# A change to a kernel

A Trainium2 kernel in Tile. Each change is traced through the code before it is run; then its result is given, and at the end why.

## The inputs

From the reference program:

~~~python
kernel_name = 'mk_conv_preact_d2_conv_nchw256_38b39b'
~~~

The reference program's inputs, by name, type and shape:

~~~text
x: float32 [8, 256, 64, 64]
L0_conv_w_qkv: float32 [768, 256]
L0_conv_w_kg: float32 [36, 192]
L0_conv_b_kg: float32 [36]
L0_conv_alpha: float32 []
L0_conv_beta: float32 []
L0_conv_w_proj: float32 [256, 256]
L1_conv_w_off: float32 [27, 256, 3, 3]
L1_conv_b_off: float32 [27]
L1_conv_w: float32 [256, 256, 3, 3]
~~~

## The kernel

This version passes the check below.

~~~python
from contextlib import ExitStack
import numpy as np
import concourse.bass as bass
import concourse.tile as tile
from concourse import mybir
from concourse._compat import with_exitstack
F32 = mybir.dt.float32
I32 = mybir.dt.int32
AF = mybir.ActivationFunctionType
ALU = mybir.AluOpType
AX = mybir.AxisListType
PSUM = bass.MemoryType.PSUM
DRAM = bass.MemoryType.DRAM
P = 128
C = 256
NT = C // P
H = W = 64
L = H * W
WP = W + 2
R = 8
N = R * W
NB = N // P
NC = H // R
KK = 9
HEADS = 4
NOM = 27
ENTRIES = (H + 2) * WP + 1
ES = 2 * C
T = 8
KT = T + 2
NK = KT * KT
TC = W // T
NH = 2
GROUP = 8
EPS = 1e-5
SLOTS = NC * KK
BLOCKS = SLOTS * NB
SUM_AHEAD = 6
SCALE_AHEAD = SUM_AHEAD + 2
GATHERS = 10
LEAD = SUM_AHEAD + GATHERS
STEPS = 2 * SLOTS
STEPS_AHEAD = 12
STEPS_FIRST = 7 + 1
@with_exitstack
def preact_kernel(ctx: ExitStack, tc: tile.TileContext, a: dict, out: bass.AP):
    nc = tc.nc
    x = a["x"]
    B = x.shape[0]
    const = ctx.enter_context(tc.tile_pool(name="const", bufs=1))
    dram = ctx.enter_context(tc.tile_pool(name="dram", bufs=1, space=DRAM))
    image = const.tile([P, NT, L], F32, tag="x", name="x")
    kept = [dram.tile([P, NT, L], F32, tag=f"x1{i}", name=f"x1{i}") for i in range(2)]
    sources = x.rearrange("b (t p) l -> b p t l", p=P)
    def load_chunk(b, c, queue=nc.sync):
        s = slice(c * N, (c + 1) * N)
        queue.dma_start(image[:, :, s], sources[b][:, :, s])
    def const_tile(name, shape, queue=nc.scalar):
        t = const.tile(shape, F32, tag=name, name=name)
        queue.dma_start(t, a[name])
        return t
    for c in (0, 2, 4, 6, 7):
        load_chunk(0, c)
    gp = ctx.enter_context(tc.tile_pool(name="gp", bufs=GATHERS))
    w_qkv = [gp.tile([96, 4, C], F32, tag="g", name=f"w_qkv{i}") for i in range(2)]
    for i in range(2):
        nc.scalar.dma_start(w_qkv[i], a["w_qkv"][:, 4 * i : 4 * i + 4, :])
    w_kgT = gp.tile([96, 8, KK], F32, tag="g", name="w_kgT")
    nc.scalar.dma_start(w_kgT, a["w_kgT"])
    for c in (1, 3, 5):
        load_chunk(0, c, nc.scalar)
    alpha = const_tile("alpha", [P, 1])
    gmat = const_tile("gmat", [P, P])
    bkg = const_tile("bkg", [P, 1])
    w_qkvT = const_tile("w_qkvT", [P, NT, 3 * C])
    ident = const_tile("ident", [P, P])
    near_k = const_tile("near_k", [P, NK])
    spread = const_tile("spread", [P, NK], nc.sync)
    near = const_tile("near", [NK, T * T], nc.sync)
    turn_y = const_tile("turn_y", [P, 3, KK], nc.sync)
    turn_x = const_tile("turn_x", [P, 3, 3], nc.sync)
    beta = const_tile("beta", [P, 1], nc.sync)
    w_projT = const_tile("w_projT", [P, NT, C], nc.sync)
    w_off = const_tile("w_off", [P, NT, KK, 32], nc.sync)
    b_off = const_tile("b_off", [P, 1], nc.sync)
    base = const_tile("base", [P, NC * NB, 2 * KK], nc.sync)
    eps = const.tile([P, 1], F32, tag="eps", name="eps")
    nc.vector.memset(eps, EPS)
    one = const.tile([P, 1], F32, name="one")
    nc.vector.memset(one, 1.0)
    wts2 = []
    for i in range(2):
        t = const.tile([P, NB, HEADS, 32], F32, tag=f"wts{i}", name=f"wts{i}")
        nc.vector.memset(t, 0.0)
        wts2.append(t)
    xns = [const.tile([P, NT, R + 2, WP], F32, tag=f"xn{i}", name=f"xn{i}") for i in range(3)]
    for t in xns:
        nc.gpsimd.memset(t, 0.0)
    kt = const.tile([P, NT, R + 2, WP], F32, tag="k", name="k")
    vt = const.tile([P, NT, TC, KT, KT], F32, tag="v", name="v")
    nc.gpsimd.memset(kt, 0.0)
    nc.gpsimd.memset(vt, 0.0)
    w_effT = const.tile([P, NT, P // 2], F32, tag="w_effT", name="w_effT")
    nc.vector.memset(w_effT, 0.0)
    zero = gp.tile([P, 2 * ES], F32, tag="g", name="zero")
    nc.vector.memset(zero, 0.0)
    tables = []
    for i in range(min(2, B)):
        t = dram.tile([ENTRIES, ES], F32, tag=f"table{i}", name=f"table{i}")
        tables.append(t)
        nc.sync.dma_start(t[:WP], zero[:WP, :ES])
        nc.sync.dma_start(
            t[WP - 1 : WP - 1 + H * WP].rearrange("(r x) e -> r (x e)", x=WP)[:, : 2 * ES],
            zero[:H],
        )
        for o in range(H * WP, ENTRIES, P):
            n = min(P, ENTRIES - o)
            nc.sync.dma_start(t[o : o + n], zero[:n, :ES])
    w_conv = const_tile("w_conv", [P, NT, KK, C], nc.sync)
    p1 = ctx.enter_context(tc.tile_pool(name="p1", bufs=1))
    p2 = ctx.enter_context(tc.tile_pool(name="p2", bufs=2))
    wp = ctx.enter_context(tc.tile_pool(name="wp", bufs=4))
    ps_a = ctx.enter_context(tc.tile_pool(name="ps_a", bufs=4, space=PSUM))
    ps_t = ctx.enter_context(tc.tile_pool(name="ps_t", bufs=2, space=PSUM))
    ps_o = ctx.enter_context(tc.tile_pool(name="ps_o", bufs=NT, space=PSUM))
    def psum_a(name):
        return ps_a.tile([P, 512], F32, tag="a", name=name)
    class Norm:
        def __init__(self, stats, name):
            self.name = name
            self.mv = mv = p1.tile([P, NT, 2], F32, tag="mv", name=f"mv_{name}")
            for ct in range(NT):
                nc.vector.bn_aggr(mv[:, ct, :], stats[:, ct].rearrange("p c s -> p (c s)"))
        def means(self):
            mv, name = self.mv, self.name
            ps = psum_a(f"gn_{name}")
            nc.tensor.matmul(ps[:, 0:NT], gmat, mv[:, :, 0], start=True, stop=True)
            self.gn = gn = p2.tile([P, 3, NT], F32, tag="gn", name=f"gn_{name}")
            nc.vector.tensor_copy(gn[:, 0, :], ps[:, 0:NT])
            self.d = d = p1.tile([P, NT], F32, tag="gnd", name=f"gnd_{name}")
            nc.vector.tensor_sub(d, mv[:, :, 0], gn[:, 0, :])
            nc.vector.tensor_mul(d, d, d)
            nc.vector.tensor_add(d, d, mv[:, :, 1])
        def ready(self):
            gn, name = self.gn, self.name
            ps = psum_a(f"gv_{name}")
            nc.tensor.matmul(ps[:, 0:NT], gmat, self.d, start=True, stop=True)
            std = p1.tile([P, NT], F32, tag="gns", name=f"gns_{name}")
            nc.scalar.activation(std, ps[:, 0:NT], AF.Sqrt, bias=eps)
            nc.vector.reciprocal(gn[:, 1, :], std)
            nc.vector.scalar_tensor_tensor(
                gn[:, 2, :], gn[:, 0, :], -1.0, gn[:, 1, :], ALU.mult, ALU.mult
            )
            return gn
    def folded():
        ps = psum_a("eff")[:, : NT * HEADS * KK].rearrange(
            "p (c h k) -> p c h k", c=NT, h=HEADS
        )
        for ct in range(NT):
            for h in range(HEADS):
                for i in range(2):
                    nc.tensor.matmul(
                        ps[:, ct, h, :],
                        w_qkv[h // 2][:, 2 * (h % 2) + i, ct * P : (ct + 1) * P],
                        w_kgT[:, 2 * h + i, :],
                        start=(i == 0),
                        stop=(i == 1),
                    )
        return ps
    def fold(ps):
        for ct in range(NT):
            nc.vector.tensor_scalar(
                w_effT[:, ct, 0 : HEADS * KK],
                ps[:, ct].rearrange("p h k -> p (h k)"),
                alpha,
                None,
                ALU.mult,
            )
        nc.vector.tensor_scalar(bkg, bkg, alpha, None, ALU.mult)
    def normed(xt, gn, c, at, above=None, cts=range(NT)):
        xn = xns[at]
        lo, hi = max(0, R * c - 1), min(H, R * c + R + 1)
        if above is not None:
            kept = 2 if c + 1 < NC else 1
            lo += kept
            nc.vector.tensor_scalar(
                xn[:, :, 0:kept, 1 : W + 1],
                xns[above][:, :, R : R + kept, 1 : W + 1],
                one,
                None,
                ALU.mult,
            )
        if c == 0 and 0 in cts:
            nc.vector.memset(xn[:, :, 0, :], 0.0)
        if c == NC - 1 and 0 in cts:
            nc.vector.memset(xn[:, :, R + 1, :], 0.0)
        even = lo + (hi - lo) // 2 * 2
        for a, b in [(lo, even)] + [(even, hi)] * (even < hi):
            o = a - (R * c - 1)
            for ct in cts:
                nc.vector.tensor_scalar(
                    xn[:, ct, o : o + b - a, 1 : W + 1],
                    xt[:, ct, a * W : b * W].rearrange("p (r w) -> p r w", w=W),
                    gn[:, 0, ct : ct + 1],
                    gn[:, 1, ct : ct + 1],
                    ALU.subtract,
                    ALU.mult,
                )
        return xn
    def strided(t, step, n, offset, size):
        ap = [list(d) for d in t.ap]
        return bass.AP(
            tensor=t.tensor, offset=t.offset + offset, ap=[ap[0], [step, n], *ap[1:-1], [1, size]]
        )
    def window(t, ct, k):
        dy, dx = divmod(k, 3)
        if ct is None:
            return t[:, :, dy : dy + R, dx : dx + W]
        return t[:, ct, dy : dy + R, dx : dx + W]
    stats0: dict = {}
    norm0: dict = {}
    def first_stats(b, c):
        if c == 0:
            stats0[b] = p2.tile([P, NT, NC, 6], F32, tag="stats0", name=f"stats0_{b}")
        for ct in range(NT):
            nc.vector.bn_stats(
                stats0[b][:, ct, c, :], image[:, ct, c * N : (c + 1) * N]
            )
        if c == NC - 1:
            norm0[b] = Norm(stats0[b], f"0_{b}")
    class Attention:
        G = NB * HEADS
        def __init__(self, b, c, xn, stats):
            self.c, self.u, self.xn, self.stats = c, f"{b}_{c}", xn, stats
            self.xt, self.b = image, b
        def q(self, m):
            if m == 0:
                self.qt = p1.tile([P, NT, N], F32, tag="q", name=f"q_{self.u}")
            ps = psum_a(f"psq_{self.u}_{m}")
            for ct in range(NT):
                nc.tensor.matmul(
                    ps,
                    w_qkvT[:, ct, m * P : (m + 1) * P],
                    window(self.xn, ct, 4),
                    start=(ct == 0),
                    stop=(ct == NT - 1),
                )
            nc.scalar.copy(
                self.qt[:, m].rearrange("p (t y x) -> p y t x", y=T, x=T),
                ps.rearrange("p (y t x) -> p y t x", y=T, x=T),
            )
        def carry_k(self):
            if self.c + 1 < NC:
                nc.scalar.copy(kt[:, :, 0:2, :], kt[:, :, R : R + 2, :])
        def carry_v(self):
            if self.c + 1 < NC:
                nc.scalar.copy(
                    vt[:, :, :, 0:2, :].rearrange("p c t y x -> p (c t) (y x)"),
                    vt[:, :, :, R : R + 2, :].rearrange("p c t y x -> p (c t) (y x)"),
                )
        def keyed(self, which, m, to):
            for lo, hi in [(0, 2)] * (self.c == 0) + [(2, R + 2)]:
                ps = psum_a(f"ps{'qkv'[which]}_{self.u}_{lo}_{m}")
                o = which * C + m * P
                for ct in range(NT):
                    nc.tensor.matmul(
                        ps[:, : (hi - lo) * W],
                        w_qkvT[:, ct, o : o + P],
                        self.xn[:, ct, lo:hi, 1 : W + 1],
                        start=(ct == 0),
                        stop=(ct == NT - 1),
                    )
                to(lo, hi, ps[:, : (hi - lo) * W].rearrange("p (r w) -> p r w", w=W))
        def k(self, m):
            self.keyed(
                1, m, lambda lo, hi, ps: nc.scalar.copy(kt[:, m, lo:hi, 1 : W + 1], ps)
            )
        def v(self, m):
            def to(lo, hi, ps):
                nc.scalar.copy(
                    vt[:, m, 1 : TC - 1, lo:hi, :], strided(ps, T, TC - 2, T - 1, KT)
                )
                nc.scalar.copy(
                    strided(vt[:, m, 0, lo:hi, :], (TC - 1) * NK - 1, 2, 1, KT - 1),
                    strided(ps, W - KT + 1, 2, 0, KT - 1),
                )
            self.keyed(2, m, to)
        def products(self, jj):
            if jj == 0:
                self.qk = p1.tile([P, NB, NT, 2, NK], F32, tag="qk", name=f"qk_{self.u}")
            qk = self.qk
            self.both = both = [psum_a(f"qk_{self.u}_{jj}_{h}") for h in range(2)]
            for ct in range(NT):
                for j in range(2):
                    for t in range(2):
                        o = 2 * (2 * jj + j) + t
                        for h in range(2):
                            r = slice(64 * h, 64 * h + 64)
                            n = (2 * j + ct) * NK
                            nc.tensor.matmul(
                                both[h][64 * t : 64 * t + 64, n : n + NK],
                                self.qt[r, ct, o * T * T : (o + 1) * T * T],
                                kt[r, ct, :, T * o : T * o + KT],
                                start=True,
                                stop=True,
                            )
            o = 4 * (jj + 1) * T * T
            holds[:] = [self.qt[:, NT - 1, o - 1 : o]]
        def masked(self, jj):
            for h in range(2):
                nc.vector.tensor_mul(
                    self.qk[:, 2 * jj : 2 * jj + 2, :, h, :],
                    self.both[h][:, : 4 * NK].rearrange("p (j c k) -> p j c k", j=2, c=NT),
                    near_k.unsqueeze(1).unsqueeze(1).to_broadcast([P, 2, NT, NK]),
                )
        def logits_1(self):
            G = self.G
            qk = self.qk.rearrange("p j c h (y x) -> p (j c h y) x", x=KT)
            by = p1.tile([P, G * KT, 3], F32, tag="tw", name=f"by_{self.u}")
            nc.vector.tensor_reduce(
                by, qk[:, :, 0:9].rearrange("p g (a x) -> p g x a", x=3), AX.X, ALU.add
            )
            nc.vector.tensor_add(by[:, :, 0], by[:, :, 0], qk[:, :, 9])
            self.by = by.rearrange("p (g y) x -> p g (y x)", y=KT)
        def logits_2(self):
            G, by = self.G, self.by
            self.lt = lt = p1.tile([P, G, KK], F32, tag="lt", name=f"lt_{self.u}")
            nc.vector.tensor_reduce(
                lt, by[:, :, 0:27].rearrange("p g (a k) -> p g k a", k=KK), AX.X, ALU.add
            )
            nc.vector.tensor_add(lt[:, :, 0:3], lt[:, :, 0:3], by[:, :, 27:30])
        def generated(self):
            ps = psum_a(f"gen_{self.u}")
            for ct in range(NT):
                nc.tensor.matmul(
                    ps[64 * ct : 64 * ct + 64, :],
                    w_effT[:, ct],
                    window(self.xn, ct, 4),
                    start=True,
                    stop=True,
                )
            self.gs = gs = p1.tile([P, N], F32, tag="gs", name=f"gs_{self.u}")
            nc.scalar.activation(
                gs.rearrange("p (t y x) -> p y t x", y=T, x=T),
                ps.rearrange("p (y t x) -> p y t x", y=T, x=T),
                AF.Identity,
                bias=bkg,
            )
        def turned(self):
            ps = psum_a(f"gt_{self.u}")
            for j in range(NB):
                nc.tensor.transpose(
                    ps[:, j * P : (j + 1) * P], self.gs[:, j * P : (j + 1) * P], ident
                )
            self.gt = ps
        def summed(self):
            ps, n = self.gt, HEADS * KK
            self.kb = kb = p1.tile([P, self.G, KK], F32, tag="kb", name=f"kb_{self.u}")
            nc.vector.tensor_reduce(
                kb.rearrange("p (j h) k -> p j (h k)", j=NB),
                ps.rearrange("p (j c k) -> p j k c", j=NB, c=NT)[:, :, 0:n],
                AX.X,
                ALU.add,
            )
        def softmax_1(self):
            G, u, lt = self.G, self.u, self.lt
            mx = p1.tile([P, G], F32, tag="mx", name=f"mx_{u}")
            nc.vector.tensor_reduce(mx, lt, AX.X, ALU.max)
            nc.vector.tensor_sub(lt, lt, mx.unsqueeze(2).to_broadcast([P, G, KK]))
            nc.scalar.activation(lt, lt, AF.Exp)
        def softmax_2(self):
            G, e = self.G, self.lt
            sm = p1.tile([P, G], F32, tag="sm", name=f"sm_{self.u}")
            nc.vector.tensor_reduce(sm, e, AX.X, ALU.add)
            nc.vector.reciprocal(sm, sm)
            nc.vector.tensor_mul(e, e, sm.unsqueeze(2).to_broadcast([P, G, KK]))
        def twisted(self):
            G, kb, u = self.G, self.kb, self.u
            tw = p1.tile([P, G, 3, KK], F32, tag="tw", name=f"tw_{u}")
            nc.vector.tensor_mul(
                tw,
                kb.unsqueeze(2).to_broadcast([P, G, 3, KK]),
                turn_y.unsqueeze(1).to_broadcast([P, G, 3, KK]),
            )
            nc.vector.tensor_reduce(
                kb.rearrange("p g (a x) -> p g a x", a=3),
                tw.rearrange("p g a (y x) -> p g a x y", y=3),
                AX.X,
                ALU.add,
            )
            tw = p1.tile([P, G * 3, 3, 3], F32, tag="tw", name=f"tx_{u}")
            nc.vector.tensor_mul(
                tw,
                kb.rearrange("p g (a x) -> p (g a) x", a=3)
                .unsqueeze(2)
                .to_broadcast([P, G * 3, 3, 3]),
                turn_x.unsqueeze(1).to_broadcast([P, G * 3, 3, 3]),
            )
            nc.vector.tensor_reduce(
                kb.rearrange("p g (a c) -> p (g a) c", c=3), tw, AX.X, ALU.add
            )
        def softmax_3(self):
            nc.vector.scalar_tensor_tensor(
                wts2[self.c % 2].rearrange("p j h k -> p (j h) k")[:, :, 0:KK],
                self.lt,
                beta,
                self.kb,
                ALU.mult,
                ALU.add,
            )
        def weights(self):
            ps = psum_a(f"w_{self.u}")
            for j in range(NB):
                nc.tensor.transpose(
                    ps[:, j * P : (j + 1) * P],
                    wts2[self.c % 2][:, j].rearrange("p h k -> p (h k)"),
                    ident,
                )
            self.wsb = p1.tile([P, N], F32, tag="gs", name=f"wsb_{self.u}")
            nc.scalar.copy(self.wsb, ps)
        def spread_weights(self):
            self.wk = []
            for h in range(HEADS):
                ps = psum_a(f"wk_{self.u}_{h}")
                nc.tensor.matmul(
                    ps[:NK],
                    spread[32 * h : 32 * h + KK],
                    self.wsb[32 * h : 32 * h + KK],
                    start=True,
                    stop=True,
                )
                wk = p2.tile([NK, N], F32, tag="wk", name=f"wk_{self.u}_{h}", bufs=HEADS)
                nc.vector.tensor_mul(
                    wk.rearrange("p (t n) -> p t n", n=T * T),
                    ps[:NK].rearrange("p (t n) -> p t n", n=T * T),
                    near.unsqueeze(1).to_broadcast([NK, TC, T * T]),
                )
                self.wk.append(wk)
        def keys(self, i):
            self.vk = p1.tile([NK, TC // NH, C], F32, tag="vk", name=f"vk_{self.u}_{i}")
            for j in range(TC // NH // 2):
                ps = psum_a(f"vk_{self.u}_{i}_{j}")
                for t in range(2):
                    o = TC // NH * i + 2 * j + t
                    for ct in range(NT):
                        nc.tensor.transpose(
                            ps[:NK, t * C + ct * P : t * C + (ct + 1) * P],
                            vt[:, ct, o].rearrange("p y x -> p (y x)"),
                            ident,
                        )
                nc.scalar.copy(
                    self.vk[:, 2 * j : 2 * j + 2, :].rearrange("p t c -> p (t c)"), ps[:NK]
                )
        def weighted(self, i):
            n = N // NH
            if i == 0:
                self.acc = p1.tile([P, NT, N], F32, tag="q", name=f"acc_{self.u}")
            av = psum_a(f"av_{self.u}_{i}").rearrange("p (m n) -> p m n", m=NT)
            for g in range(2):
                for t in range(TC // NH):
                    for h in range(2):
                        o = 64 * (2 * g + h)
                        nc.tensor.matmul(
                            av[64 * h : 64 * h + 64, g, t * T * T : (t + 1) * T * T],
                            self.vk[:, t, o : o + 64],
                            self.wk[2 * g + h][:, i * n + t * T * T : i * n + (t + 1) * T * T],
                            start=True,
                            stop=True,
                        )
            nc.scalar.copy(self.acc[:, :, i * n : (i + 1) * n], av)
            holds[:] = [self.vk[:, TC // NH - 1, C - 1 : C]]
        def project(self, m):
            ps = psum_a(f"proj_{self.u}_{m}")
            for ct in range(NT):
                nc.tensor.matmul(
                    ps,
                    w_projT[:, ct, m * P : (m + 1) * P],
                    self.acc[:, ct].rearrange("p (t y x) -> p y t x", y=T, x=T),
                    start=(ct == 0),
                    stop=(ct == NT - 1),
                )
            return ps
        def add(self, m, ps):
            x1 = self.xt[:, m, self.c * N : (self.c + 1) * N]
            nc.vector.tensor_add(x1, ps, x1)
        def second_stats(self):
            for ct in range(NT):
                nc.vector.bn_stats(
                    self.stats[:, ct, self.c, :],
                    self.xt[:, ct, self.c * N : (self.c + 1) * N],
                )
            if self.b + 1 == B:
                return
            s = slice(self.c * N, (self.c + 1) * N)
            nc.sync.dma_start(kept[self.b % 2][:, :, s], self.xt[:, :, s])
    def attention(b):
        xt = image
        first, only = b == 0, b + 1 == B
        jobs, due[:] = due[:], []
        gn = norm0[b]
        gn.means()
        for job in jobs[:1]:
            job()
        stats = p2.tile([P, NT, NC, 6], F32, tag="stats", name=f"stats1_{b}")
        yield None
        gn = gn.ready()
        yield None
        xn = normed(xt, gn, 0, 2)
        for job in jobs[1:2]:
            job()
        yield None
        d = added = None
        for c in range(NC):
            if c != 1:
                a_ = Attention(b, c, xn, stats)
                a_.q(0)
                if c == 0:
                    for job in jobs[2:3]:
                        job()
                if added:
                    added.second_stats()
                if c in (2, 4, 5, 6, 7) or only and c > 2:
                    yield None
                    if c == 2:
                        for job in jobs[4:5]:
                            job()
                a_.q(1)
                yield None if c in (0, 2) else "quiet"
            else:
                a_ = follows
            ahead_of = c + 1 < NC
            at = 2 * (c % 2)
            a_.k(0)
            if ahead_of:
                xn = normed(xt, gn, c + 1, at, cts=(0,))
            yield None if ahead_of else "quiet"
            a_.k(1)
            if ahead_of:
                normed(xt, gn, c + 1, at, cts=(1,))
            yield None if ahead_of else "quiet"
            if d and not first:
                d.keys(0)
            a_.products(0)
            if c == 0:
                for job in jobs[3:4]:
                    job()
            yield None if c == 0 else "quiet"
            a_.generated()
            a_.masked(0)
            yield None
            a_.products(1)
            a_.turned()
            yield "quiet"
            if d:
                d.weighted(0)
            else:
                a_.v(0)
            a_.masked(1)
            a_.summed()
            yield None
            a_.logits_1()
            a_.carry_k()
            if d:
                d.keys(1)
                d.carry_v()
                yield None
                a_.v(0)
                a_.logits_2()
                a_.softmax_1()
                yield None
                d.weighted(1)
                a_.twisted()
            else:
                a_.v(1)
                a_.logits_2()
                yield None
                a_.softmax_1()
                a_.twisted()
                follows = Attention(b, 1, xn, stats)
                follows.q(0)
            yield None
            if d:
                a_.v(1)
            else:
                follows.q(1)
            a_.softmax_2()
            a_.softmax_3()
            yield None
            if d:
                d.add(0, d.project(0))
                yield None
            a_.weights()
            if only and c == 2:
                yield "quiet"
            if d:
                d.add(1, d.project(1))
                added = d
            yield None
            a_.spread_weights()
            if first:
                a_.keys(0)
            yield None
            d = a_
        if not first:
            d.keys(0)
        added.second_stats()
        yield None
        d.weighted(0)
        yield "quiet"
        d.keys(1)
        yield "quiet"
        d.weighted(1)
        yield "quiet"
        if not first:
            later[0]()
        yield "quiet"
        d.add(0, d.project(0))
        d.add(1, d.project(1))
        d.second_stats()
        gn = Norm(stats, f"1_{b}")
        yield None
        if not first:
            later[1]()
        yield "quiet"
        gn.means()
        yield None
        gn.ready()
        yield gn.gn
    def prepare(b, gn):
        xt = image
        entries = tables[b % 2][: (H + 2) * WP].rearrange("(r x) e -> r x e", x=WP)
        zs: dict = {}
        def flat(c):
            zs[c] = []
            for ct in range(NT):
                z = p2.tile([P, N], F32, tag="wk", name=f"z_{b}_{c}_{ct}", bufs=HEADS)
                nc.scalar.activation(
                    z.rearrange("p (i h w) -> p h i w", h=2, w=W),
                    xt[:, ct, c * N : (c + 1) * N].rearrange("p (h i w) -> p h i w", h=2, w=W),
                    AF.Identity,
                    scale=gn[:, 1, ct : ct + 1],
                    bias=gn[:, 2, ct : ct + 1],
                )
                zs[c].append(z)
        def to_table(c):
            z = zs.pop(c)
            tag = ("qk", "vk", "q")[c % 3]
            ts = p1.tile([P, R // 2, C], F32, tag=tag, name=f"ts_{b}_{c}")
            for i in range(0, R // 2, 2):
                ps = psum_a(f"ptab_{b}_{c}_{i}").rearrange("p (j e) -> p j e", j=2)
                for j in range(2):
                    for ct in range(NT):
                        nc.tensor.transpose(
                            ps[:, j, ct * P : (ct + 1) * P],
                            z[ct][:, (i + j) * P : (i + j + 1) * P],
                            ident,
                        )
                nc.scalar.copy(ts[:, i : i + 2, :], ps)
            y = R * c
            for h in range(2):
                t = ts[W * h : W * h + W]
                ap = [list(d) for d in t.ap]
                pairs = bass.AP(
                    tensor=t.tensor, offset=t.offset, ap=[ap[0], [C, R // 2 - 1], [1, 2 * C]]
                )
                o = y + 1 + R // 2 * h
                nc.sync.dma_start(
                    entries[o : o + R // 2 - 1, 1 : W + 1].rearrange("r x e -> x r e"), pairs
                )
            for r, e, i in [(y + R // 2, 0, R // 2 - 1), (y, C, 0)]:
                for h in range(2):
                    nc.sync.dma_start(
                        entries[r + R // 2 * h, 1 : W + 1, e : e + C],
                        ts[W * h : W * h + W, i, :],
                    )
        class Offsets:
            def __init__(self, c, xn):
                self.c, self.xn = c, xn
            def part(self, lo, hi):
                if lo == 0:
                    self.ps = psum_a(f"om_{b}_{self.c}")
                for n in range(lo, hi):
                    k, ct = divmod(n, NT)
                    tail = n - (KK * NT - 2)
                    for half in range(1 if tail < 0 else 2):
                        g = n % 4 if tail < 0 else tail + 2 * half
                        cols, ys = slice(0, N), slice(0, R)
                        if tail >= 0:
                            cols = slice(half * N // 2, (half + 1) * N // 2)
                            ys = slice(half * R // 2, (half + 1) * R // 2)
                        nc.tensor.matmul(
                            self.ps[32 * g : 32 * g + 32, cols],
                            w_off[:, ct, k, :],
                            window(self.xn, ct, k)[:, ys],
                            start=(n < 4),
                            stop=(tail >= 0),
                        )
                if hi == KK * NT:
                    self.om = p1.tile([P, N], F32, tag="gs", name=f"om_{b}_{self.c}")
                    nc.scalar.activation(self.om, self.ps, AF.Identity, bias=b_off)
            def first(self):
                self.part(0, 8)
            def rest(self):
                self.part(8, KK * NT)
            def all(self):
                self.part(0, KK * NT)
            def turned(self, at=0):
                c = self.c
                ps = psum_a(f"omt_{b}_{c}")
                for j in range(NB):
                    nc.tensor.transpose(
                        ps[:, j * P : (j + 1) * P], self.om[:, j * P : (j + 1) * P], ident
                    )
                if at == 0:
                    turns[:] = [
                        p2.tile([P, 2 * NB, NOM], F32, tag="omt", name=f"omt_{b}_{c}", bufs=3)
                    ]
                nc.vector.tensor_reduce(
                    turns[0][:, at * NB : (at + 1) * NB],
                    ps.rearrange("p (b g o) -> p b o g", b=NB, g=4)[:, :, 0:NOM],
                    AX.X,
                    ALU.add,
                )
                return turns[0]
            def positions(self):
                positions(self.c, self.turned())
        turns: list = []
        def positions(c, omt, many=1):
            u = f"{b}_{c}"
            n = many * NB
            omt = omt[:, 0:n]
            def small(name, *shape, dt=F32):
                t = p1.tile([P, 2 * NB, *shape], dt, tag=name, name=f"{name}_{u}")
                return t[:, 0:n]
            mk = small("mk", KK)
            nc.scalar.activation(mk, omt[:, :, 18:27], AF.Sigmoid)
            pos = small("pos", 2 * KK)
            nc.vector.tensor_add(pos, omt[:, :, 0:18], base[:, c * NB : c * NB + n, :])
            nc.vector.tensor_scalar(pos, pos, -1.0, float(H), ALU.max, ALU.min)
            pi = small("pi", 2 * KK, dt=I32)
            nc.vector.tensor_copy(pi, pos)
            gt = small("gt", 2 * KK)
            nc.vector.tensor_sub(gt, pos, pi)
            fr = small("fr", KK, 2, 2).rearrange("p b k x y -> p (b k) x y")
            pos2 = pos.rearrange("p b (k d) -> p (b k) d", d=2)
            gt2 = gt.rearrange("p b (k d) -> p (b k) d", d=2)
            nc.vector.scalar_tensor_tensor(
                fr[:, :, :, 1], gt2, 0.0, gt2, ALU.is_lt, ALU.add
            )
            fl = small("fl", 2 * KK)
            fl2 = fl.rearrange("p b (k d) -> p (b k) d", d=2)
            nc.vector.tensor_sub(fl2, pos2, fr[:, :, :, 1])
            nc.vector.tensor_scalar(fr[:, :, :, 0], fr[:, :, :, 1], -1.0, 1.0, ALU.mult, ALU.add)
            nc.vector.tensor_mul(
                fr[:, :, 0, :],
                fr[:, :, 0, :],
                mk.rearrange("p b k -> p (b k)").unsqueeze(2).to_broadcast([P, n * KK, 2]),
            )
            idx = wp.tile([P, 2 * NB, KK], I32, tag="idx", name=f"idx_{u}")[:, 0:n]
            wt = wp.tile([P, 2 * NB, KK, 4], F32, tag="wt", name=f"wt_{u}")[:, 0:n]
            for m in range(many):
                found[b, c + m] = tuple(t[:, m * NB : (m + 1) * NB] for t in (idx, wt))
            nc.vector.tensor_mul(
                wt.rearrange("p b k (x y) -> p (b k) x y", y=2),
                fr[:, :, 0, :].unsqueeze(2).to_broadcast([P, n * KK, 2, 2]),
                fr[:, :, 1, :].unsqueeze(3).to_broadcast([P, n * KK, 2, 2]),
            )
            fi = small("fi", KK).rearrange("p b k -> p (b k)")
            nc.vector.tensor_scalar(
                fi, fl2[:, :, 0], float(WP * ES), float((WP + 1) * ES), ALU.mult, ALU.add
            )
            nc.vector.scalar_tensor_tensor(
                idx.rearrange("p b k -> p (b k)"),
                fl2[:, :, 1],
                float(ES),
                fi,
                ALU.mult,
                ALU.add,
            )
        xn = normed(xt, gn, 0, 0)
        flat(0)
        yield
        if b > 0:
            later[2]()
        yield
        if b + 1 == B:
            to_table(0)
            flat(1)
            yield
            o = Offsets(0, xn)
            o.all()
            flat(2)
            yield
            for c in range(1, NC):
                to_table(c)
                if c == 1:
                    o.positions()
                if c + 2 < NC:
                    flat(c + 2)
                if 1 < c < 6:
                    yield
                yield
            done = taken[b]
            for c, h in zip(range(1, NC), (1, 8, 13, 43, 48, 79, 84)):
                while done < STEPS + STEPS_AHEAD + h:
                    yield
                    done += 1
                o = Offsets(c, normed(xt, gn, c, c % 3))
                yield
                o.first()
                yield
                o.rest()
                yield
                o.positions()
                yield
                done += 4
            return
        def next_normed(c):
            xn = normed(xt, gn, c, c % 3, (c - 1) % 3)
            if c > NC - 4:
                flat(c)
            if c == 1:
                load_chunk(b + 1, 0)
            load_chunk(b + 1, c)
            return xn
        o, pairs = None, {}
        def turn(o):
            pairs[o.c // 2] = o.turned(o.c % 2)
        xn = {0: xn}
        def normed_at(c, part):
            for n in {
                (NC - 4, 0): [NC - 3],
                (NC - 4, 1): [NC - 2],
                (NC - 3, 0): [NC - 1],
            }.get((c, part), [c + 1] if part and c < NC - 4 else []):
                xn[n] = next_normed(n)
        for c in range(NC - 2):
            to_table(c)
            if o:
                turn(o)
            if c == 2:
                positions(0, pairs[0], 2)
            if c <= NC - 4:
                flat(c + 1)
            normed_at(c, 0)
            yield
            o = Offsets(c, xn[c])
            o.all()
            if c > 0:
                first_stats(b + 1, c - 1)
            normed_at(c, 1)
            yield
        to_table(NC - 2)
        six = Offsets(NC - 2, xn[NC - 2])
        first_stats(b + 1, NC - 3)
        yield
        to_table(NC - 1)
        turn(o)
        first_stats(b + 1, NC - 2)
        yield
        six.part(0, 6)
        first_stats(b + 1, NC - 1)
        yield
        six.part(6, 12)
        o = Offsets(NC - 1, xn[NC - 1])
        later[:] = [o.first, o.rest, o.positions]
        due[:] = [
            lambda: six.part(12, KK * NT),
            lambda: turn(six),
            lambda: positions(2, pairs[1], 2),
            lambda: positions(4, pairs[2], 2),
            lambda: positions(6, pairs[3]),
        ]
        yield "quiet"
    found: dict = {}
    later: list = []
    due: list = []
    taken: dict = {}
    def fronts():
        for b in range(B):
            gn = None
            taken[b] = 0
            for got in attention(b):
                gn = got
                taken[b] += 1
                yield got == "quiet"
            for got in prepare(b, gn):
                taken[b] += 1
                yield got == "quiet"
    state: dict = {}
    rows: dict = {}
    sums: dict = {}
    holds: list = []
    marks = const.tile([P, 2], F32, name="marks")
    held, rest = (marks[:, i : i + 1] for i in range(2))
    pause = const.tile([P, 160], F32, name="pause")
    def gather(i):
        if i >= B * BLOCKS:
            return
        b, n = divmod(i, BLOCKS)
        c, k, j = n // NB // KK, n // NB % KK, n % NB
        g = gp.tile([P, 4 * C], F32, tag="g", name=f"g_{i}")
        nc.gpsimd.indirect_dma_start(
            out=g,
            out_offset=None,
            in_=tables[b % 2],
            in_offset=bass.IndirectOffsetOnAxis(ap=found[b, c][0][:, j, k : k + 1], axis=1),
        )
        rows[i] = g
    def scale(i):
        if i >= B * BLOCKS:
            return
        b, n = divmod(i, BLOCKS)
        c, k, j = n // NB // KK, n // NB % KK, n % NB
        s = gp.tile([P, C], F32, tag="s", name=f"s_{i}", bufs=NB + SUM_AHEAD)
        g, w = rows.pop(i), found[b, c][1][:, j, k]
        nc.scalar.activation(s, g[:, 0:C], AF.Copy, scale=w[:, 0:1])
        sums[i] = s, g, w
    def sum_corners(i):
        work = [sums[n] for n in (i, i + 1) if n in sums]
        for q in range(1, 4):
            for s, g, w in work:
                nc.vector.scalar_tensor_tensor(
                    s, g[:, q * C : (q + 1) * C], w[:, q : q + 1], s, ALU.mult, ALU.add
                )
    def ahead(i):
        scale(i + SCALE_AHEAD)
        scale(i + SCALE_AHEAD + 1)
        if state.pop("quiet", False) or i >= (B - 1) * BLOCKS:
            nc.vector.memset(rest, 0.0)
        sum_corners(i + SUM_AHEAD)
    def gathers(i):
        if holds:
            nc.gpsimd.memset(holds.pop(), 0.0)
        last = i >= (B - 1) * BLOCKS
        if last and i % NB == 0:
            nc.gpsimd.tensor_copy(held, state["v", i // NB % SLOTS][:, NT - 1, N - 1 : N])
        for n in range(2):
            gather(i + LEAD + n)
            if last:
                nc.gpsimd.memset(pause, 0.0)
    def transposes(b, n):
        c, k = divmod(n, KK)
        u = f"{b}_{c}_{k}"
        pt = [ps_t.tile([P, NB, P], F32, tag="t", name=f"pt_{u}_{ct}") for ct in range(NT)]
        for j in range(NB):
            s = sums.pop(b * BLOCKS + NB * n + j)[0]
            for ct in range(NT):
                nc.tensor.transpose(pt[ct][:, j, :], s[:, ct * P : (ct + 1) * P], ident)
        v = p2.tile([P, NT, N], F32, tag="vt", name=f"vt_{u}")
        for ct in range(NT):
            nc.scalar.copy(v[:, ct, :], pt[ct].rearrange("p b n -> p (b n)"))
        state["v", n] = v
    def product(b, n, m):
        c, k = divmod(n, KK)
        if k == KK // 2 and m == 0:
            if b + 1 < B:
                r = p1.tile([P, NT, N], F32, tag="r", name=f"r_{b}_{c}")
                nc.sync.dma_start(r, kept[b % 2][:, :, c * N : (c + 1) * N])
                state["r"] = r
        if k == 0:
            state["po"] = state.get("po", [None] * NT)[:]
            if b + 1 == B and c % 2:
                state["po"][m] = psum_a(f"po_{b}_{c}_{m}")
            else:
                state["po"][m] = ps_o.tile([P, 512], F32, tag="o", name=f"po_{b}_{c}_{m}")
        po, v = state["po"], state["v", n]
        if m == NT - 1:
            del state["v", n]
        for ct in range(NT):
            nc.tensor.matmul(
                po[m],
                w_conv[:, ct, k, m * P : (m + 1) * P],
                v[:, ct, :],
                start=(k == 0 and ct == 0),
                stop=(b + 1 < B and k == KK - 1 and ct == NT - 1),
            )
        if b + 1 == B and k == KK - 1:
            x1 = image[:, m, c * N : (c + 1) * N]
            nc.tensor.matmul(po[m], ident, x1, start=False, stop=True)
    def finished(b, c, m):
        if m == 0:
            state["y"] = p1.tile([P, NT, N], F32, tag="y", name=f"y_{b}_{c}")
        nc.scalar.copy(state["y"][:, m], state["po"][m])
    def stored(b, c, m=slice(0, NT)):
        r = state["y"][:, m]
        if b + 1 < B:
            r, y = state["r"][:, m], r
            nc.vector.tensor_add(r, y, r)
        nc.sync.dma_start(
            out[b].rearrange("(t p) l -> p t l", p=P)[:, m, c * N : (c + 1) * N], r
        )
    ordered = {
        mybir.EngineType.PE,
        mybir.EngineType.Activation,
        mybir.EngineType.DVE,
        mybir.EngineType.Pool,
    }
    with tc.manual_schedule(engines=ordered):
        ps = folded()
        for c in (0, 2, 1, 4, 3, 6, 5, 7):
            first_stats(0, c)
        fold(ps)
        steps = fronts()
        for n in range(STEPS):
            next(steps, None)
        for n in range(STEPS_FIRST - 4):
            next(steps, None)
        for i in range(GATHERS):
            gather(i)
        for i in range(0, SUM_AHEAD, 2):
            if i == 0:
                scale(0)
                scale(1)
            scale(i + 2)
            scale(i + 3)
            sum_corners(i)
            gather(i + GATHERS)
            gather(i + GATHERS + 1)
            for n in range(2 if i == 0 else 1):
                next(steps, None)
        done = STEPS + STEPS_FIRST
        last = None
        for n in range(B * SLOTS + 1):
            late, last = last, None
            if n > 0 and n % KK == 0:
                last = divmod(n // KK - 1, NC)
            for m in range(NT):
                if n < B * SLOTS:
                    if m == 0:
                        transposes(*divmod(n, SLOTS))
                    if not last:
                        ahead(NB * n + 2 * m)
                if late and m == 0:
                    stored(*late)
                if n > 0:
                    product(*divmod(n - 1, SLOTS), m)
                if last:
                    finished(*last, m)
                    ahead(NB * n + 2 * m)
                    if n == B * SLOTS:
                        stored(*last, slice(m, m + 1))
                h = NT * n + m + 1
                goal = h * STEPS + min(h, STEPS) * (STEPS_AHEAD - STEPS_FIRST)
                while (done - STEPS - STEPS_FIRST) * STEPS < goal:
                    state["quiet"] = next(steps, True)
                    done += 1
                if n < B * SLOTS:
                    gathers(NB * n + 2 * m)
def _constants():
    p = np.arange(P)
    k = np.arange(KK)
    f = np.float32
    gmat = (p[:, None] // GROUP == p[None] // GROUP).astype(f) / f(GROUP)
    key, at = np.arange(NK), np.arange(T * T)
    ky, kx = key // KT, key % KT
    dy, dx = ky[:, None] - at // T, kx[:, None] - at % T
    near = ((dy >= 0) & (dy <= 2) & (dx >= 0) & (dx <= 2)).astype(f)
    spread = np.zeros((P, NK), f)
    for g in range(HEADS):
        spread[32 * g + ky % 3 * 3 + kx % 3, key] = 1
    a, i = np.arange(3)[:, None], np.arange(3)
    turns = ((i + np.arange(3)[:, None, None] - a) % 3 == 0).astype(f)
    turn_y = np.repeat(turns[p % (T * T) // T % 3], 3, axis=2)
    turn_x = turns[p % T % 3]
    base = np.zeros((P, NC * NB, KK, 2), f)
    base[..., 0] = (2 * np.arange(NC * NB)[None, :, None] + p[:, None, None] // W) + k // 3 - 1
    base[..., 1] = (p[:, None, None] % W) + k % 3 - 1
    return {
        "gmat": gmat,
        "spread": spread,
        "near": near,
        "near_k": np.concatenate([near.T, near.T]),
        "turn_y": turn_y,
        "turn_x": turn_x,
        "base": base.reshape(P, NC * NB, 2 * KK),
        "ident": np.eye(P, dtype=f),
    }
def _laid_out(x, w_qkv, w_kg, b_kg, alpha, beta, w_proj, w_off, b_off, w):
    off = np.zeros((P, NT, KK, 32), np.float32)
    off[..., :NOM] = w_off.reshape(NOM, NT, P, KK).transpose(2, 1, 3, 0)
    boff = np.zeros((P, 1), np.float32)
    boff[:NOM, 0] = b_off
    bkg = np.zeros((P, 1), np.float32)
    bkg[: HEADS * KK, 0] = b_kg.reshape(HEADS * KK)
    return {
        "x": x.reshape(x.shape[0], C, L),
        "w_qkvT": w_qkv.reshape(3 * C, NT, P).transpose(2, 1, 0),
        "w_qkv": w_qkv.reshape(8, 96, C).transpose(1, 0, 2),
        "w_kgT": w_kg.reshape(HEADS, KK, 2, 96).transpose(3, 0, 2, 1).reshape(96, 8, KK),
        "bkg": bkg,
        "alpha": np.broadcast_to(alpha.reshape(1, 1), (P, 1)),
        "beta": np.broadcast_to(beta.reshape(1, 1), (P, 1)),
        "w_projT": w_proj.reshape(C, NT, P).transpose(2, 1, 0),
        "w_off": off,
        "b_off": boff,
        "w_conv": w.reshape(C, NT, P, KK).transpose(2, 1, 3, 0),
    }
def kernel(**inputs):
    import concourse.bacc as _bacc
    from concourse.bass_utils import run_bass_kernel_spmd as _run
    v = {n.split("_conv_")[-1]: np.asarray(t) for n, t in inputs.items()}
    arrays = {f"in_{n}_dram": np.ascontiguousarray(t) for n, t in {**_laid_out(**v), **_constants()}.items()}
    nc = _bacc.Bacc("TRN2", target_bir_lowering=False, num_devices=1)
    args = {
        n[3:-5]: nc.dram_tensor(n, t.shape, mybir.dt.from_np(t.dtype), kind="ExternalInput").ap()
        for n, t in arrays.items()
    }
    b = v["x"].shape[0]
    out = nc.dram_tensor("out_0_dram", (b, C, L), F32, kind="ExternalOutput").ap()
    with tile.TileContext(nc) as tc:
        preact_kernel(tc, args, out)
    r = _run(nc, [arrays], core_ids=[0])
    return r.results[0]["out_0_dram"].reshape(b, C, H, W)
~~~

## The check

Each version is built for the chip and then run in the instruction-level simulator with its race detector on. The run must end, and the outputs must be finite and agree with the reference within bounds. A version can fail by a data race, a semaphore race, a deadlock, NaN or inf, wrong values, a read of memory that it has not written, or a refusal by the build. The simulator fills memory that was never written with NaN and refuses most reads of bytes that still belong to an earlier tile. Tile gives a tile its slot at its first write; tiles of one tag take their slots in the order in which the code first writes them, while other ready work may be reordered; a deadlock over slots is found when the kernel is built. The race detector takes semaphore waits and drains, with what follows from them, as order. Queue order serves between TensorE's matmuls and transposes, except in the row-tile case below; on another engine it does not order a compute instruction's write after an earlier compute instruction's read, whatever the distance. It also counts as data races, when nothing orders them, two engines on one PSUM bank and 32-partition quadrant, reads included; two matmuls from different row tiles of one tiling mode into one bank and quadrant; and two Pool instructions in which different Q7 cores both read or both write the same 16 partitions, the cores being counted from each operand's start partition. A wait on an engine's compute instruction covers its earlier compute instructions. Most reads of SBUF or PSUM bytes last written under another tensor's name are refused, padding included.

## Change 1, to the kernel above

~~~diff
--- before.py
+++ after.py
@@ -495,7 +495,7 @@
             nc.sync.dma_start(kept[self.b % 2][:, :, s], self.xt[:, :, s])
     def attention(b):
         xt = image
-        first, only = b == 0, b + 1 == B
+        first = b == 0
         jobs, due[:] = due[:], []
         gn = norm0[b]
         gn.means()
@@ -519,7 +519,7 @@
                         job()
                 if added:
                     added.second_stats()
-                if c in (2, 4, 5, 6, 7) or only and c > 2:
+                if c in (2, 4, 5, 6, 7):
                     yield None
                     if c == 2:
                         for job in jobs[4:5]:
@@ -590,8 +590,6 @@
                 d.add(0, d.project(0))
                 yield None
             a_.weights()
-            if only and c == 2:
-                yield "quiet"
             if d:
                 d.add(1, d.project(1))
                 added = d
@@ -725,6 +723,7 @@
             def positions(self):
                 positions(self.c, self.turned())
         turns: list = []
+        more = b + 1 < B
         def positions(c, omt, many=1):
             u = f"{b}_{c}"
             n = many * NB
@@ -783,45 +782,14 @@
         if b > 0:
             later[2]()
         yield
-        if b + 1 == B:
-            to_table(0)
-            flat(1)
-            yield
-            o = Offsets(0, xn)
-            o.all()
-            flat(2)
-            yield
-            for c in range(1, NC):
-                to_table(c)
-                if c == 1:
-                    o.positions()
-                if c + 2 < NC:
-                    flat(c + 2)
-                if 1 < c < 6:
-                    yield
-                yield
-            done = taken[b]
-            for c, h in zip(range(1, NC), (1, 8, 13, 43, 48, 79, 84)):
-                while done < STEPS + STEPS_AHEAD + h:
-                    yield
-                    done += 1
-                o = Offsets(c, normed(xt, gn, c, c % 3))
-                yield
-                o.first()
-                yield
-                o.rest()
-                yield
-                o.positions()
-                yield
-                done += 4
-            return
         def next_normed(c):
             xn = normed(xt, gn, c, c % 3, (c - 1) % 3)
             if c > NC - 4:
                 flat(c)
-            if c == 1:
+            if more and c == 1:
                 load_chunk(b + 1, 0)
-            load_chunk(b + 1, c)
+            if more:
+                load_chunk(b + 1, c)
             return xn
         o, pairs = None, {}
         def turn(o):
@@ -846,23 +814,43 @@
             yield
             o = Offsets(c, xn[c])
             o.all()
-            if c > 0:
+            if more and c > 0:
                 first_stats(b + 1, c - 1)
             normed_at(c, 1)
             yield
         to_table(NC - 2)
         six = Offsets(NC - 2, xn[NC - 2])
-        first_stats(b + 1, NC - 3)
+        if more:
+            first_stats(b + 1, NC - 3)
         yield
         to_table(NC - 1)
         turn(o)
-        first_stats(b + 1, NC - 2)
+        if more:
+            first_stats(b + 1, NC - 2)
         yield
         six.part(0, 6)
-        first_stats(b + 1, NC - 1)
+        if more:
+            first_stats(b + 1, NC - 1)
         yield
         six.part(6, 12)
         o = Offsets(NC - 1, xn[NC - 1])
+        if not more:
+            yield
+            six.part(12, KK * NT)
+            positions(2, pairs[1], 2)
+            yield
+            turn(six)
+            yield
+            for n in range(0, KK * NT, 6):
+                o.part(n, n + 6)
+                if n == 6:
+                    positions(4, pairs[2], 2)
+                yield
+            turn(o)
+            yield
+            positions(6, pairs[3], 2)
+            yield
+            return
         later[:] = [o.first, o.rest, o.positions]
         due[:] = [
             lambda: six.part(12, KK * NT),
@@ -875,17 +863,13 @@
     found: dict = {}
     later: list = []
     due: list = []
-    taken: dict = {}
     def fronts():
         for b in range(B):
             gn = None
-            taken[b] = 0
             for got in attention(b):
                 gn = got
-                taken[b] += 1
                 yield got == "quiet"
             for got in prepare(b, gn):
-                taken[b] += 1
                 yield got == "quiet"
     state: dict = {}
     rows: dict = {}
@@ -932,8 +916,8 @@
     def gathers(i):
         if holds:
             nc.gpsimd.memset(holds.pop(), 0.0)
-        last = i >= (B - 1) * BLOCKS
-        if last and i % NB == 0:
+        last = i + LEAD >= (B - 1) * BLOCKS
+        if i >= (B - 1) * BLOCKS and i % NB == 0:
             nc.gpsimd.tensor_copy(held, state["v", i // NB % SLOTS][:, NT - 1, N - 1 : N])
         for n in range(2):
             gather(i + LEAD + n)
~~~

### Trace

**1. The diff, hunk by hunk.**
- `attention`: `only` goes. For the last image this removes the extra yield at c = 3 and the "quiet" yield at c = 2.
- `prepare`: `more = b + 1 < B` is added. The last image's own branch goes, with its paced one-chunk `positions` and its `taken` counter.
- `next_normed`, `first_stats`: the loads and statistics of image b+1 are guarded by `more`.
- New tail under `if not more`: `six.part(12, KK * NT)`, `positions(2, …, 2)`, `turn(six)`, three parts of `o`, `positions(4, …, 2)`, `turn(o)`, `positions(6, pairs[3], 2)`. Tags touched include psum "a", "omt" (3 slots), "idx" and "wt" (4 slots each).
- `fronts`: `taken` goes.
- `gathers`: `last` now starts LEAD = 16 blocks sooner, so `pause` memsets begin sooner. The `held` copy keeps its old condition.

**2. Names and guards.** Does anything still read `only` or `taken`? `only` was read at the two removed places and `taken` only in the removed branch. `more` is assigned before the generator body calls `next_normed`. With `more` false, `image` is not overwritten for the last image, which `product` still needs for `x1 = image[:, m, …]`. This closes.

**3. Yields of `attention`.** The opening gives 3. Chunk 0 gives 1 + 11 = 12. With `d` set, the common part gives 13, so c = 1 gives 13, c = 2 gives 15, c = 3 gives 14 and c = 4..7 give 15 each. The loop total is 12 + 13 + 15 + 14 + 60 = 114. The closing part gives 9. The sum is 126.

A non-last `prepare` gives 2 + 12 + 3 + 1 = 18, and 126 + 18 = 144 = STEPS, so the count agrees with the passing code's constant. Image b's front therefore starts after 144b steps.

**4. Yields of the new last `prepare`.** Steps 1 and 2 are the opening. The loop over six chunks ends at 14, with `positions(0, pairs[0], 2)` in step 7. `to_table(6)` is in 15, `to_table(7)` in 16 and `six.part(0, 6)` in 17. `six.part(6, 12)` ends at the new yield 18. Then come `positions(2…)` in 19, `turn(six)` in 20, the parts of `o` in 21, 22 (with `positions(4…)`) and 23, `turn(o)` in 24 and `positions(6…)` in 25. Relative to the image start, those four positions calls fall in steps 133, 145, 148 and 151.

**5. Are positions and table ready for the gathers?** The main loop has h = 2n + m + 1 and i = 4n + 2m = 2(h − 1). `gather(i + LEAD + n)` first reaches block 288b at i = 288b − 16, so h = 144b − 7.

For b = 1, h = 137 gives done = 152 + ceil(137·148/144) = 152 + 141 = 293, which is step 149 of image 1. `to_table(7)` was in step 142 and `positions(0…)` in 133. The steps run before `gathers` in the same trip, so `found[1, 0]` exists and all table writes precede the gather in code. Later chunks need their positions 18 trips apart, so they are ready too. Being early enough is closed; being too early is still open.

**6. "omt" with three slots.** The fourth tile, `pairs[3]`, is first written by `turn(six)` in step 146. It needs the slot of `pairs[0]`, whose last reader is `positions(0…)` in step 133. `pairs[1]` was also read in 145. `turn(o)` has c = 7, hence at = 1, and fills the second half of the same tile before `positions(6, pairs[3], 2)` reads both halves. This closes.

**7. "idx" and "wt" with four slots: who holds them when image b writes its own?** A non-last image makes five tiles of each: pairs at 0, 2 and 4 by `due`/the loop, a single `positions(6, pairs[3])` through `due`, and a single chunk 7 through `later[2]`, which is `o.positions`. The new last image makes four pairs. Its first three writes take the slots of the previous image's tiles for 2, 4 and 6. The fourth must take the slot of the previous image's chunk 7 tile.
- Step 133 needs the previous pair 2–3 finished; those conv blocks are long past.
- Step 148 needs the previous chunk 6 finished. Its last block 251 is summed at i = 244, h = 123, while step 148 comes at h = 136. This holds.
- Step 151 needs the previous chunk 7 finished.

**8. The last case with numbers, b = 1.** Step 151 is done = 295. The loop `while (done - STEPS - STEPS_FIRST) * STEPS < goal` at h = 138 gives 152 + ceil(141.83) = 294, and at h = 139 gives 152 + ceil(142.86) = 295. So `positions(6, pairs[3], 2)` is issued at h = 139, n = 69, m = 0, i = 276.

By then `ahead(276)` has issued `scale(284)`, `scale(285)` and `sum_corners(282)`, which covers 282 and 283. Blocks 284 to 287 of image 0 belong to chunk 7. `scale(286)` and `scale(287)` come at i = 278, h = 140. `sum_corners(284)` comes at h = 140 and `sum_corners(286)` at i = 280, h = 141. They read `w[:, q : q + 1]`, with w taken from `found[0, 7][1]`, the old chunk 7 "wt" tile.

For "idx" the last gather, block 287, is at i = 270, h = 136, so that tag is free in time. For a later last image, done = 156 + h and step 151 falls at h = 144b − 5, with readers still at 144b − 4 and 144b − 3. The result is the same for every B ≥ 2.

**9. What follows in the schedule?** At h = 139 all four "wt" slots are held: the old chunk 7, and the new 0, 2 and 4. The new pairs' readers all come later too, so no slot is free. The write `nc.vector.tensor_mul(wt.rearrange(…))` needs the old chunk 7 tile released after `sum_corners(286)`. Both are DVE instructions, and `ordered` under `tc.manual_schedule(engines=ordered)` contains DVE, so the code order stands: the write precedes the reads it waits for. Could reordering save it? Not on an engine kept in that order. The removed branch had held such writes back with `while done < STEPS + STEPS_AHEAD + h`, i.e. past step 157; that pacing is gone.

**10. Remaining places.** The earlier `pause` memsets stay on Pool, nothing reads them, and Tile orders the repeated writes of that tile. `o.part(n, n + 6)` reaches hi = 18 at n = 12 and writes `om` before `turn(o)`. Both close. With B = 1 the four tiles would fit, but the two tables and the `kept` buffers point to several images.

**11. Weighing.** The one fault found is the "wt" slot cycle: the new pair 6–7 is written two trips before the previous image's chunk 7 is fully summed, on the same in-order engine. It is fixed by the code order, so it does not depend on timing. The forecast is a deadlock over slots, found when the kernel is built.

Verdict before the run: it deadlocks (chance of passing: 5 in 100).

### Result

The version deadlocked.

~~~text
DeadlockException: Deadlock detected!
Tile wt_7_6_45774 (needed by I-45775, InstTensorTensor from kernel.py::762) is waiting for a slot of tag 'wt' of pool 'wp' (bufs=4); all of that tag's slots are held by wt_6_7_44617, wt_7_0_44909, wt_7_2_45531, wt_7_4_45645.
Tile g_2022_45801 (needed by I-45804, InstDMACopy from kernel.py::887) is waiting for a slot of tag 'g' of pool 'gp' (bufs=10); all of that tag's slots are held by g_2012_45603, g_2013_45607, g_2014_45650, g_2015_45654, g_2016_45695, g_2017_45700, g_2018_45723, g_2019_45728, g_2020_45779, g_2021_45784.
If the tiles on a line above must be live at the same time, raise bufs= for their tag or give some of them another tag.
  line 1095, in kernel: with tile.TileContext(nc) as tc:
~~~

## Trying a fix

Steps 8 and 9 found this fault. With b = 7, `wt_7_6` waits for `wt_6_7`, whose last sum, `sum_corners(2014)`, follows at h = 1005; the write comes at h = 1003. `g_2022` waits behind it, since the sum freeing `g_2012` follows the write on DVE.

~~~diff
--- before.py
+++ after.py
@@ -849,4 +849,6 @@
             turn(o)
             yield
+            for n in range(3):
+                yield
             positions(6, pairs[3], 2)
             yield
~~~

Three more yields move the last call from step 151 to step 154, issued at h = 144b - 2 = 1006, one trip after the final sum of the previous image. Chunk 6 of image 7 is gathered about a hundred trips later, so its positions are still ready. No buffer grows. The remaining risk is a race or slot fault elsewhere in the new tail, hidden by the deadlock; its other slot uses recount cleanly. Chance of passing: 88 in 100.

The patched version passed the check.

The run bears out that the fault lay in where the pacing put the last `positions` call; the patched version was not run on a chip. The patch cures the fault for the check. By the count two yields suffice, since step 153 follows `ahead(2008)` within h = 1005; the third is a margin of one trip. It gives up a little of the early start of `positions(6, pairs[3], 2)` and keeps the paired tail.

## Why change 1 failed

The rule comes from the build's message and the code: a new tile of a tag whose slots are all held waits for a release, and on an engine in `ordered` that release cannot come from an instruction behind the waiting write.

In the kernel above the last image's fourth `wt` write, there that of chunk 3 alone, was held back by `while done < STEPS + STEPS_AHEAD + h`, with h = 13.

On a chip. The build stops while the instructions are being ordered, so no program exists and nothing reaches a chip.

The trace in hindsight. The forecast was right. Steps 7 and 8 decided it: the fourth pair must take the chunk 7 slot, and its write comes before that tile's last readers. Step 9 rested on what `tc.manual_schedule(engines=ordered)` does, whose body is not printed; the message bears out that the order held. Step 10 left B open and guessed several images; the name `wt_7_6`, asked for while `g_2012` is still held, shows that image 7 is the last, so there are eight. The trace named no second fault, and the patched version, which changes only the pacing of that write, showed none.

To carry over. When a change moves the first write of a slot-limited tile in the code order, as by removing pacing yields or merging tiles into pairs, find the tiles that then hold the tag's slots. Check, with the real loop counts, that one of them can be released without an instruction that stands behind the new write on its ordered engine or that waits for such an instruction.
